# A change to a kernel

A Trainium2 kernel in raw Bass. Each change is traced through the code before it is run; then its result is given, and at the end why.

## The inputs

The reference program's inputs, by name, type and shape:

~~~text
L0_attn_x: float32 [1, 1024, 256]
L0_attn_wq: float32 [256, 256]
L0_attn_wk: float32 [256, 256]
L0_attn_wv: float32 [256, 256]
L0_attn_wo: float32 [256, 256]
L0_ffn_gate_weight: float32 [64, 256]
L0_ffn_w_gate: float32 [64, 256, 96]
L0_ffn_w_up: float32 [64, 256, 96]
L0_ffn_w_down: float32 [64, 96, 256]
~~~

## The kernel

This version passes the check below. Parts that the changes do not touch are left out, as marked.

~~~python
from contextlib import ExitStack
import concourse.bass as bass
from concourse import mybir
F32 = mybir.dt.float32
F32R = mybir.dt.float32r
BF16 = mybir.dt.bfloat16
I32 = mybir.dt.int32
U32 = mybir.dt.uint32
ALU = mybir.AluOpType
ACT = mybir.ActivationFunctionType
AX = mybir.AxisListType
P = 128
N = 1024
D = 256
NT = N // P
DC = D // P
H = 16
DK = D // H
HG = 4
G = H // HG
VW = 32
VC = 20
E = 64
K = 8
I = 96
W_ROW = DC * 2 * I
EXTRA = 32
EXTRA_BITS = 5
CAP = P + EXTRA
EG = 4
NG = E // EG
XR = 272
ID, WEIGHT = D, D + 1
XROWS = N * K + 2 * P
SPILL_UNITS = 2 * P
TURN = 21
SPILL_TURNS = 3
BIG = float(1 << 20)
GBUFS = 4
MASKED = -1.0e30
TAKEN = -3.0e38
EPS = 1e-5
LN_BATCHES = (0, 2, 5, NT)
BOUNDED = "the table is made of experts clamped to E - 1"
B_BANKS, PV_BANK, A_BANKS = (0, 1, 2), 3, (5, 6, 7)
RING, GU_BANKS, X_BANK, EXTRA_BANK = (0, 1, 2), (3, 4, 5), 6, 7
HALF = N // 2
CT = NT // 2
NEG_LAG = 2
LEAD, LEAD_STEPS, LAST_STEPS = 48, 8, 4
WORK = HG * NT * (NT + 1) // 2
PACE = {(0, 0): WORK + 8, (0, 1): WORK + 104, (1, 0): 2 * WORK + 8, (1, 1): 2 * WORK + 72}
STAGE_DMAS = 5
SLOTS = 3
BEFORE_EXPERTS = 2
def a_units(i):
    if i < CT:
        low, width = [], (i + 1) * P
    else:
        low, width = [((j,), 0, HALF, False) for j in range(HG)], (i + 1 - CT) * P
    heads = min(HG, HALF // width)
    return low + [(tuple(range(j, j + heads)), HALF if i >= CT else 0, width, True) for j in range(0, HG, heads)]
def attention_steps():
    return [(c, kt) for c in range(2) for kt in reversed(range((c + 1) * CT))]
STEPS = attention_steps()
NS = len(STEPS)
def span(step):
    c, kt = STEPS[step]
    return c, kt, max(kt * P, c * HALF), (c + 1) * HALF
def attention_order():
    stream = []
    for g in range(G):
        for c in range(2):
            for n, i in enumerate(reversed(range(c * CT, (c + 1) * CT))):
                units = a_units(i)
                for u, (heads, _, width, _) in enumerate(units):
                    stream.append((len(heads) * width // P, [("max", g, i, u)]))
                    if u == NEG_LAG - 1 and n == 0 and (g, c) != (0, 0):
                        stream.append((0, [("neg", g, 0) if c else ("neg", g - 1, 1)]))
    stream.append((0, [("neg", G - 1, 1)]))
    at, taken = {}, [0]
    def fill(key, share):
        here = at[key] = []
        while stream and (taken[0] < share or stream[0][0] == 0):
            work, units = stream.pop(0)
            taken[0] += work
            here += units
        return here
    for step in range(LEAD_STEPS):
        fill((-1, step, 0), LEAD * (step + 1) // LEAD_STEPS)
    done = LEAD
    for g in range(G):
        if g == BEFORE_EXPERTS:
            for m in range(E):
                fill(("experts", m), done + (G * WORK - done) * (m + 2) // E)
        for step, (c, _) in enumerate(STEPS):
            for j in range(HG):
                goal = PACE.get((g, c), G * WORK)
                before = done if c == 0 else PACE.get((g, 0), G * WORK)
                n, of = (step * HG + j, CT * HG) if c == 0 else ((step - CT) * HG + j, NT * HG)
                here = fill((g, step, j), before + (goal - before) * (n + 1) // of)
                if j == 0:
                    here += {(g, 6): [("post", g, 0)], (g, 1): [("post", g - 1, 1)] if g else [],
                             (0, 5): [("table", 0), ("table", 1)],
                             (2, 3): [("attq", 0, 0)], (2, 4): [("outp", 0, 0)], (2, 5): [("outp", 0, 1)],
                             (2, 8): [("attq", 0, 1)], (2, 9): [("outp", 0, 2)], (2, 10): [("outp", 0, 3)],
                             (3, 8): [("attq", 1, 0)], (3, 9): [("outp", 1, 0)], (3, 10): [("outp", 1, 1)],
                             }.get((g, step), [])
        done = PACE.get((g, 1), G * WORK)
    for step, last in enumerate(([], [("post", G - 1, 1)], [("attq", 1, 1)], [("outp", 1, 2), ("outp", 1, 3)])):
        at[(G, step, 0)] = last
    return at
def ring_order():
    order = [("x", 0, 0), ("x", 0, 1)]
    for n in range(NG):
        for p in range(2):
            order += [("x", n + 1, p)] if n + 1 < NG else []
            order += [("y", n, p)]
    return order
def build(nc, x, cos, sin, w_in, w_out, w_gu, w_down, out):
    ctx = ExitStack()
    with ctx:
        def sb(name, shape, dt=F32):
            return ctx.enter_context(nc.sbuf_tensor(name, shape, dt))
        def sem(name):
            return ctx.enter_context(nc.semaphore(name))
        def dram(name, shape, dt=F32):
            return nc.dram_tensor(name, shape, dt).ap()
        WIN = 3 * D + E
        LUMP = 2 * P
        qk_parts = dram("qk_parts", [2 * D, 2, N])
        xd = dram("expert_rows", [XROWS, XR])
        yd = dram("rank_results", [N * K, D])
        x_sb = sb("x_sb", [P, NT, D])
        rows_sb = [sb(f"rows{a}", [P, NT * XR]) for a in range(2)]
        rows, rows_twin = (r[:, :].rearrange("p (t d) -> p t d", d=XR) for r in rows_sb)
        w_out_sb = sb("w_out_sb", [P, DC, D])
        ident = sb("ident", [P, P])
        ones = sb("ones", [P, P])
        ident_b = sb("ident_b", [P, P], BF16)
        ones_b = sb("ones_b", [P, P], BF16)
        zero_b = sb("zero_b", [P, P], BF16)
        before_b = sb("before_b", [P, P], BF16)
        mask_kq = sb("mask_kq", [P, P], BF16)
        fill_b = sb("fill_b", [P, 512], BF16)
        zero = sb("zero", [P, 512])
        part = sb("part", [P, 1])
        stats = sb("stats", [P, NT, 6])
        moments = sb("moments", [P, NT, 2])
        rstd = sb("rstd", [P, NT])
        var_eps = sb("var_eps", [P, NT])
        minus_half = sb("minus_half", [P, NT])
        v_aug = sb("v_aug", [P, NT, H, VC])
        mx = sb("mx", [P, 2, 2, HG, CT])
        mx_low = sb("mx_low", [P, 2, HG, CT])
        neg_hi = sb("neg_hi", [HG * CT, 2, 2, P], F32R)
        neg_lo = sb("neg_lo", [HG * CT, 2, 2, P], F32R)
        att_raw = sb("att_raw", [P, N])
        rec = sb("rec", [P, 4, HG])
        att = sb("att", [P, NT, D])
        routing = sb("routing", [P, 3, NT * E])
        logits, slot_map, weight_map = (routing[:, a, :].rearrange("p (t e) -> p t e", e=E) for a in range(3))
        top_v = sb("top_v", [P, NT, K])
        chosen = sb("chosen", [P, NT, E], BF16)
        top_s = sb("top_s", [P, NT])
        top_r = sb("top_r", [P, NT])
        slot_f = sb("slot_f", [P, NT, K])
        slot_i = sb("slot_i", [P, NT, K], I32)
        expert_at = sb("expert_at", [P, E])
        hi_f = sb("hi_f", [P, NT, K])
        lo_f = sb("lo_f", [P, NT, K])
        at_i = sb("at_i", [P, NT, K], I32)
        at_f = sb("at_f", [P, NT, K])
        meta = sb("meta", [P, NT, K, 2])
        cnt = sb("cnt", [P, E])
        c_end = sb("c_end", [P, E])
        first_row = sb("first_row", [P, E])
        first_i = sb("first_i", [1, E], I32)
        part_i = sb("part_i", [P, 2], I32)
        lane = sb("lane", [P, 2])
        lane_f = sb("lane_f", [P, 1])
        drop = sb("drop", [P, NG, EG + 1])
        drop_spill = sb("drop_spill", [P, SPILL_UNITS // EG])
        drop_now = sb("drop_now", [P, 1])
        dst = sb("dst", [P, 4, EG + 1], I32)
        w_slot = sb("w_slot", [P, 4, EG + 1])
        n_i = sb("n_i", [P, 2, E], I32)
        n_e = sb("n_e", [P, E])
        vectors = sb("vectors", [P, 4, E])
        columns = sb("columns", [P, 4])
        unit_at = sb("unit_at", [P, SPILL_UNITS])
        steps_f = sb("steps_f", [P, SPILL_TURNS])
        steps_i = sb("steps_i", [P, 1], I32)
        att_flat = att[:, :, :].rearrange("p t d -> p (t d)")
        spread = att_flat[:, 0:3 * SPILL_UNITS]
        inside = att_flat[:, 3 * SPILL_UNITS:4 * SPILL_UNITS]
        rest = att_flat[:, 4 * SPILL_UNITS:5 * SPILL_UNITS]
        picked = att_flat[:, 5 * SPILL_UNITS:6 * SPILL_UNITS].rearrange("p (v e) -> p v e", e=E)
        table_e = att_flat[0:1, 6 * SPILL_UNITS:7 * SPILL_UNITS].bitcast(I32)
        table_gi = routing[0:1, :, :].rearrange("p a n -> p (a n)")[:, 0:3 * SPILL_UNITS].bitcast(I32).rearrange("p (u a) -> p u a", a=3)
        y_sum = rows_sb[1][:, 0:D]
        attT_first = rows_sb[0][:, 0:N]
        attT = rows_sb[0][:, N:2 * N]
        front = ExitStack()
        def front_sb(name, shape, dt=F32):
            return front.enter_context(nc.sbuf_tensor(name, shape, dt))
        cos_sb = front_sb("cos_sb", [P, NT, DK])
        sin_sb = front_sb("sin_sb", [P, NT, DK])
        w_in_sb = front_sb("w_in_sb", [P, DC, WIN])
        xnT = front_sb("xnT", [P, DC, N])
        rope_c = front_sb("rope_c", [P, 2, 2 * D])
        rope_s = front_sb("rope_s", [P, 2, 2 * D])
        qk_rot = front_sb("qk_rot", [P, 2, 2 * D])
        front.close()
        probs = sb("probs", [P, 4, HG, HALF])
        probs_flat = probs[:, :, :, :].rearrange("p b h n -> p (b h n)")
        g_first = sb("gate_up_first", [P, EG * W_ROW])
        at = [EG * W_ROW, EG * D, (EG + 1) * XR]
        wgu = [g_first[:, :], probs_flat[:, 0:at[0]]]
        wdn = [rows_sb[0][:, 0:EG * D], probs_flat[:, at[0]:at[0] + at[1]]]
        xe = [rows_sb[1][:, 0:(EG + 1) * XR], probs_flat[:, at[0] + at[1]:sum(at)]]
        xe = [b.rearrange("p (e d) -> p e d", d=XR) for b in xe]
        key_at, key_hi, key_lo, key_rest = (att_flat[:, a * NT * E:(a + 1) * NT * E].rearrange("p (t e) -> p t e", e=E)
                                            for a in range(4))
        slot0 = [sb("qz0", [P, 2, HG, HALF], F32R), sb("kz0", [P, 2, HG, HALF], F32R)]
        second = ExitStack()
        slot1 = [second.enter_context(nc.sbuf_tensor(name, [P, 2, HG, HALF], F32R)) for name in ("qz1", "kz1")]
        second.close()
        work = sb("work", [P, 2 * 2 * HG * HALF])
        xT_size, y_size = EG * DC * CAP, EG * D
        xT = [work[:, b * xT_size:(b + 1) * xT_size].rearrange("p (e c n) -> p e c n", e=EG, c=DC) for b in range(2)]
        y_at = 2 * xT_size
        y_sb = [work[:, y_at + b * y_size:y_at + (b + 1) * y_size] for b in range(2)]
        yx_at = y_at + 2 * y_size
        yx_sb = [work[:, yx_at + b * D:yx_at + (b + 1) * D] for b in range(2)]
        h_at = yx_at + 2 * D
        def hidden_part(n):
            return work[0:I, h_at + n * CAP:h_at + (n + 1) * CAP]
# ... lines 239 to 243 left out
        part_hi = third.enter_context(nc.sbuf_tensor("part_hi", [P, 2, 4, LUMP], F32R))
        part_lo = third.enter_context(nc.sbuf_tensor("part_lo", [P, 2, 4, LUMP], F32R))
# ... lines 246 to 249 left out
        ps = ctx.enter_context(nc.psum_tensor("ps", [P, 8, 512], F32))
# ... lines 251 to 324 left out
        s_ysc = [sem(f"results_scattered{b}") for b in range(2)]
        s_sX = sem("spill_transposed")
        s_sXe = sem("spill_xT_ready")
        s_sgu = sem("spill_gate_up")
        s_sth = sem("spill_tanh")
        s_ssg = sem("spill_silu")
        s_sh = sem("spill_hidden")
        s_sdn = sem("spill_down")
        s_sye = sem("spill_result")
        s_ssc = sem("spill_results_scattered")
        s_sbeg = sem("spill_scatter_begun")
        s_all = sem("all_results_scattered")
        s_sdst = sem("spill_addressed")
        s_g = [sem(f"results_gathered{b}") for b in range(GBUFS)]
        s_sum = sem("ranks_summed")
        s_comb = sem("token_tile_combined")
        s_out = sem("stored")
        CONSTS = 12
        SPILL_LOADS = 16 * 3 * EG
        CLEARS = (4, 4, 2)
        a_at = attention_order()
        a_order = [unit for units in a_at.values() for unit in units]
        a_no = {unit: n for n, unit in enumerate(a_order)}
        places = list(a_at)
        a_before = sum(len(a_at[key]) for key in places[:places.index(("experts", 0))])
        a_after = a_before + sum(len(a_at[("experts", m)]) for m in range(E))
        neg_order = [unit[1:] for unit in a_order if unit[0] == "neg"]
        negs_before = sum(unit[0] == "neg" for unit in a_order[:a_before])
        negs_of = [[unit[1:] for m in range(n * EG, (n + 1) * EG) for unit in a_at[("experts", m)] if unit[0] == "neg"]
                   for n in range(NG)]
        bank_of = [X_BANK if a_before <= n < a_after else A_BANKS[n % len(A_BANKS)] for n in range(len(a_order))]
        ring = ring_order()
        ring_no = {turn: n for n, turn in enumerate(ring)}
        def a_bank(unit):
            return ps[:, bank_of[a_no[unit]], :]
        def b_no(g, step, j):
            return (g * NS + step) * HG + j
        def head_rows(tile, g, j, tile_no, rows_):
            c, t = divmod(tile_no, CT)
            return tile[g % SLOTS][0:rows_, c, j, t * P:(t + 1) * P]
        def ring_bank(kind, n, p):
            return ps[:, RING[ring_no[(kind, n, p)] % len(RING)], :]
        def wait_ring(eng, kind, n, p):
            turn = ring_no[(kind, n, p)] - len(RING)
            if turn >= 0:
                was, m, q = ring[turn]
                eng.wait_ge(s_Xe[q], m + 1) if was == "x" else eng.wait_ge(s_ye, 2 * m + q + 1)
        def gate_up_bank(m):
            return ps[0:I, GU_BANKS[m % len(GU_BANKS)], :]
        def token_half(tile, c, row=64):
            return tile[row:P, c, :, :].rearrange("p h n -> p (h n)")
        def loop_groups(eng, more, body):
            with eng.Fori(1, SPILL_TURNS + 1) as turn:
                with eng.If(turn <= more):
                    with eng.Fori(0, TURN) as u:
                        body(turn * TURN + u + (1 - TURN))
        def load_more(eng):
            return eng.value_load(steps_i[0:1, 0:1], min_val=0, max_val=SPILL_TURNS)
        block = ctx.enter_context(nc.Block())
        @block.sync
        def _(sp):
            xv = x.rearrange("(t p) d -> t p d", p=P)
            w_in_rows = w_in.rearrange("(c p) n -> p c n", p=P)
            for t in range(NT):
                sp.dma_start(x_sb[:, t, :], xv[t]).then_inc(s_x[t], 16)
                if t == 1:
                    sp.dma_start(w_in_sb[:, :, 0:2 * D], w_in_rows[:, :, 0:2 * D]).then_inc(s_wqk, 16)
                    sp.dma_start(w_in_sb[:, :, 2 * D:WIN], w_in_rows[:, :, 2 * D:WIN]).then_inc(s_wload, 16)
            sp.dma_start(w_out_sb[:, :, :], w_out.rearrange("(c p) n -> p c n", p=P)).then_inc(s_wload, 16)
            def store_parts(m):
                for w, (tile, ready) in enumerate(((part_hi, s_hi), (part_lo, s_lo))):
                    sp.wait_ge(ready, 2 * m + 2)
                    sp.dma_start(qk_parts[:, w, :].rearrange("(b p) n -> p b n", p=P)[:, :, m * LUMP:(m + 1) * LUMP],
                                 tile[:, m % 2, :, :].bitcast(F32)).then_inc(s_parts[m % 2], 16)
            def stage(g, c):
                n = slice(c * HALF, (c + 1) * HALF)
                f = D + g * HG * DK
                sp.wait_ge(s_clear[g % SLOTS], CLEARS[g % SLOTS])
                parts = qk_parts[f:f + HG * DK, :, n]
                for r, step, src in ((0, 1, parts), (32, 2, parts[:, 1:2]), (33, 2, parts[:, 0:1])):
                    sp.dma_start(kz[g % SLOTS][r:r // 32 * 32 + 32:step, c, :, :].bitcast(F32),
                                 src.rearrange("(j f) w n -> (f w) j n", j=HG)).then_inc(s_staged[g % SLOTS][c], 16)
                f = g * HG * DK
                for r in (0, 32):
                    sp.dma_start(qz[g % SLOTS][r:r + 2 * DK, c, :, :].bitcast(F32),
                                 qk_parts[f:f + HG * DK, :, n].rearrange("(j f) w n -> (f w) j n", j=HG),
                                 ).then_inc(s_staged[g % SLOTS][c], 16)
            def place_negmax(g, c):
                sp.wait_ge(s_neg, neg_order.index((g, c)) + 1)
                for r, src in ((96, neg_hi), (97, neg_lo)):
                    sp.dma_start(qz[g % SLOTS][r:r + 1, c, :, :].bitcast(F32).rearrange("o h (i q) -> o (h i) q", q=P),
                                 src[:, g % 2, c, :].bitcast(F32)).then_inc(s_negd[g % SLOTS][c], 16)
            for m in range(NT // 2):
                store_parts(m)
                if m == 1:
                    for b in range(2):
                        sp.wait_ge(s_parts[b], 32)
                    stage(0, 0)
            for b in range(2):
                sp.wait_ge(s_parts[b], 64)
            stage(0, 1)
            stage(1, 0)
            stage(1, 1)
            def load_gate_up(n):
                sp.dma_start(wgu[n % 2], w_gu[n].rearrange("p e w -> p (e w)")).then_inc(s_wg[n % 2], 16)
            def load_down(n):
                sp.dma_start(wdn[n % 2][0:I, :], w_down[n].rearrange("i e d -> i (e d)")).then_inc(s_wd[n % 2], 16)
            def registers(table, top):
                _, v = nc.values_load_multi_w_load_instructions(
                    table, engines=[mybir.EngineType.SP], min_val=0, max_val=top,
                    skip_runtime_bounds_check_because=BOUNDED)
                return v
            def load_rows(n):
                b = n % 2
                at = registers(first_i[0:1, n * EG:(n + 1) * EG], N * K)
                for e in range(EG):
                    sp.dma_start(xe[b][:, e, :], xd[bass.ds(at[e], P), :]).then_inc(s_xm[b], 16)
                for e in range(EG):
                    sp.dma_start(xe[b][e * EXTRA:(e + 1) * EXTRA, EG, :],
                                 xd[bass.ds(at[e] + P, EXTRA), :]).then_inc(s_xx[b], 16)
            def stage_last():
                sp.wait_ge(s_bp, b_no(0, NS - 1, HG - 1) + 1)
                stage(3, 0)
                stage(3, 1)
            place_negmax(*neg_order[0])
            load_gate_up(0)
            place_negmax(*neg_order[1])
            stage(2, 0)
            stage(2, 1)
            for g, c in neg_order[2:negs_before]:
                place_negmax(g, c)
            stage_last()
            for a in range(2):
                sp.wait_ge(s_scat[a], 16 * NT * K // 2)
            sp.wait_ge(s_first, 1)
            sp.wait_ge(s_filled, 16)
            load_rows(0)
            load_down(0)
            sp.wait_ge(s_pv, BEFORE_EXPERTS * NS)
            load_rows(1)
            load_gate_up(1)
            load_down(1)
            def load_spill(s):
                v = registers(table_gi[0:1, bass.ds(s * EG, EG), :], N * K)
                for e in range(EG):
                    n, i = (nc.s_assert_within(v[3 * e + a], 0, top, skip_runtime_bounds_check_because=BOUNDED)
                            for a, top in ((0, NG - 1), (1, EG - 1)))
                    sp.dma_start(wgu[0][:, e * W_ROW:(e + 1) * W_ROW],
                                 w_gu[bass.ds(n, 1), :, bass.ds(i, 1), :].rearrange("a p b w -> (a p) (b w)"),
                                 ).then_inc(s_spill, 16)
                    sp.dma_start(wdn[0][0:I, e * D:(e + 1) * D],
                                 w_down[bass.ds(n, 1), :, bass.ds(i, 1), :].rearrange("a p b w -> (a p) (b w)"),
                                 ).then_inc(s_spill, 16)
                    sp.dma_start(xe[0][e * EXTRA:(e + 1) * EXTRA, EG, :],
                                 xd[bass.ds(v[3 * e + 2], EXTRA), :]).then_inc(s_spill, 16)
            for n in range(NG):
                sp.wait_ge(s_gu, EG * (n + 1))
                if n + 2 < NG:
                    load_gate_up(n + 2)
                if n == 0:
                    sp.wait_ge(s_X, 2)
                    sp.wait_ge(s_Xx, 1)
                    sp.wait_ge(s_dst, 2)
                    load_rows(2)
                if n + 1 < NG:
                    sp.wait_ge(s_X, 2 * n + 4)
                    sp.wait_ge(s_Xx, n + 2)
                    sp.wait_ge(s_dst, 2 * n + 4)
                if n + 3 < NG:
                    load_rows(n + 3)
                sp.wait_ge(s_dn, 2 * n + 2)
                sp.wait_ge(s_dnx, n + 1)
                if n + 2 < NG:
                    load_down(n + 2)
                if n == NG - 2:
                    sp.wait_ge(s_table, 2)
                    load_spill(0)
                for g, c in negs_of[n]:
                    place_negmax(g, c)
            more = load_more(sp)
            def spill_group(s):
                sp.wait_ge(s_ssc, s * 16)
                sp.dma_start(drop_now[:, 0:1], drop_spill[:, bass.ds(s, 1)]).then_inc(s_spill, 16)
                load_spill(s)
            loop_groups(sp, more, spill_group)
            for b in range(2):
                sp.wait_ge(s_ysc[b], 16 * (EG + 1) * NG // 2)
            sp.wait_ge(s_ssc, more * (16 * TURN) + 16)
            sp.sem_inc(s_all, 1)
            for t in range(NT):
                sp.wait_ge(s_res, NT // 2 + t // 2 + 1)
                sp.wait_ge(s_comb, t + 1)
                sp.dma_start(out.rearrange("(t p) d -> t p d", p=P)[t], x_sb[:, t, :]).then_inc(s_out, 16)
            sp.wait_ge(s_out, 16 * NT)
        @block.gpsimd
        def _(pool):
            chained = [0]
            def link(ins):
                chained[0] += 1
                ins.then_inc(s_pchain, 1)
                pool.wait_ge(s_pchain, chained[0])
            pool.memset(zero[:, :], 0.0).then_inc(s_zero, 1)
            link(pool.memset(ident[:, :], 0.0))
            pool.affine_select(out=ident[:, :], in_=ident[:, :], compare_op=ALU.not_equal, fill=1.0, base=0,
                               pattern=[[-1, P]], channel_multiplier=1).then_inc(s_ident, 1)
            link(pool.memset(minus_half[:, :], -0.5))
            def spare_keys(b, w):
                pool.memset(token_half(kz[b], w, 0).bitcast(F32), 1.0).then_inc(s_clear[b], 1)
            def spare_queries(b, w):
                pool.memset(token_half(qz[b], w, 0).bitcast(F32), 0.0).then_inc(s_clear[b], 1)
            spare_keys(0, 0)
            for n, (lo, hi) in enumerate(zip(LN_BATCHES, LN_BATCHES[1:])):
                pool.wait_ge(s_var, hi)
                pool.tensor_tensor(rstd[:, lo:hi], var_eps[:, lo:hi], minus_half[:, lo:hi], ALU.pow).then_inc(s_rstd, 1)
                if n == 0:
                    spare_keys(0, 1)
                    pool.memset(ones[:, :], 1.0).then_inc(s_ones, 1)
            def constants(n):
                if n == 0:
                    link(pool.memset(ident_b[:, :], 0.0))
                    pool.affine_select(out=ident_b[:, :], in_=ident_b[:, :], compare_op=ALU.not_equal, fill=1.0, base=0,
                                       pattern=[[-1, P]], channel_multiplier=1).then_inc(s_const, 1)
                    pool.memset(ones_b[:, :], 1.0).then_inc(s_const, 1)
                    pool.memset(zero_b[:, :], 0.0).then_inc(s_const, 1)
                if n == 1:
                    link(pool.memset(before_b[:, :], 1.0))
                    pool.affine_select(out=before_b[:, :], in_=before_b[:, :], compare_op=ALU.is_gt, fill=0.0, base=0,
                                       pattern=[[1, P]], channel_multiplier=-1).then_inc(s_const, 1)
                if n == 2:
                    link(pool.memset(mask_kq[:, :], 0.0))
                    pool.affine_select(out=mask_kq[:, :], in_=mask_kq[:, :], compare_op=ALU.is_ge, fill=MASKED, base=0,
                                       pattern=[[1, P]], channel_multiplier=-1).then_inc(s_const, 1)
                if n == 3:
                    pool.memset(fill_b[:, :], 0.0).then_inc(s_const, 1)
                if n == 4:
                    pool.iota(part[:, :], [[0, 1]], base=0, channel_multiplier=1,
                              allow_small_or_imprecise_dtypes=True).then_inc(s_const, 1)
                    pool.iota(part_i[:, 0:1], [[0, 1]], base=0, channel_multiplier=1).then_inc(s_const, 1)
                    pool.iota(expert_at[:, :], [[4, E]], base=4, channel_multiplier=0,
                              allow_small_or_imprecise_dtypes=True).then_inc(s_const, 1)
                    pool.iota(unit_at[:, :], [[EXTRA, SPILL_UNITS]], base=0, channel_multiplier=0,
                              allow_small_or_imprecise_dtypes=True).then_inc(s_const, 1)
                    pool.iota(meta[:, :, :, 0], [[P * K, NT], [1, K]], base=0, channel_multiplier=K,
                              allow_small_or_imprecise_dtypes=True).then_inc(s_const, 1)
                if n == 6:
                    for copy in (rows, rows_twin):
                        pool.memset(copy[:, :, D:XR], 0.0).then_inc(s_pad, 1)
                if n == 5 and VC > DK + 1:
                    link(pool.memset(v_aug[:, :, :, DK + 1:VC], 0.0))
                if n == 5:
                    pool.memset(v_aug[:, :, :, DK:DK + 1], 1.0).then_inc(s_const, 1)
            for t in range(NT):
                pool.wait_ge(s_rope, 3 * (t + 1))
                if t >= 2:
                    pool.wait_ge(s_qkT, t - 1)
                pool.tensor_tensor(qk_rot[:, t % 2, :], rope_c[:, t % 2, :], rope_s[:, t % 2, :],
                                   ALU.add).then_inc(s_rot, 1)
                constants(t)
            for w in range(2):
                spare_keys(1, w)
                spare_queries(1, w)
            by_expert_at = expert_at[:, :].rearrange("p (a e) -> p a e", a=1).to_broadcast([P, NT, E])
# ... lines 587 to 608 left out
            def scatter(source, at, signal):
                pool.indirect_dma_start(yd[:, :], bass.IndirectOffsetOnAxis(ap=at, axis=0), source, None,
                                        bounds_check=N * K - 1, oob_is_err=False).then_inc(signal, 16)
# ... lines 612 to 620 left out
            def spill_group(s):
                pool.wait_ge(s_sye, s + 1)
                pool.sem_inc(s_sbeg, 1)
                scatter(yx_sb[0], dst[:, 0, EG:EG + 1], s_ssc)
# ... lines 625 to 636 left out
        def _(act):
# ... lines 638 to 640 left out
            def zeros(lo, hi, n):
                return zero[lo:hi, :].rearrange("p (a n) -> p a n", a=1).to_broadcast([hi - lo, n, 512])
            act.dma_start(xd[N * K:XROWS, :].rearrange("(a p) d -> p a d", p=P),
                          zero[:, 0:XR].rearrange("p (a n) -> p a n", a=1).to_broadcast([P, 2, XR])).then_inc(s_filled, 16)
            def spare_queries(b, w):
                act.activation(token_half(qz[b], w).rearrange("p (a n) -> p a n", n=512), zeros(64, P, HG),
                               ACT.Copy).then_inc(s_clear[b], 1)
            spare_queries(0, 0)
            spare_queries(0, 1)
            def xT_out(t):
                act.wait_ge(s_xT, t + 1)
                act.activation(xnT[:, :, t * P:(t + 1) * P],
                               ps[:, t % 2, 0:DC * P].rearrange("p (c n) -> p c n", n=P), ACT.Copy).then_inc(s_xTe, 1)
            def v_out(t):
                act.wait_ge(s_projv, t + 1)
                bank = ps[:, 4 + t % 2, :]
                act.activation(logits[:, t, :], bank[:, D:D + E], ACT.Copy)
                act.activation(v_aug[:, t, :, 0:DK], bank[:, 0:D].rearrange("p (h c) -> p h c", c=DK),
                               ACT.Copy).then_inc(s_vlog, 1)
            def hi_out(t):
                m = t // 2
                act.wait_ge(s_qkT, t + 1)
                if m >= 2:
                    act.wait_ge(s_parts[m % 2], 32 * (m // 2))
                act.activation(part_hi[:, m % 2, :, t % 2 * P:(t % 2 + 1) * P],
                               ps[:, 6 + t % 2, :].rearrange("p (b n) -> p b n", n=P), ACT.Copy).then_inc(s_hi, 1)
# ... lines 667 to 683 left out
            def exps(g, step, j):
                _, _, lo, hi = span(step)
                turn = g * NS + step
                if turn >= 4:
                    act.wait_ge(s_pv, turn - 3)
                n = b_no(g, step, j)
                act.wait_ge(s_bp, n + 1)
                here = slice(lo % HALF, (hi - 1) % HALF + 1)
                act.activation(probs[:, turn % 4, j, here], ps[:, B_BANKS[n % len(B_BANKS)], here],
                               ACT.Exp, scale=DK ** -0.5).then_inc(s_be, 1)
            def att_out(g, c):
                act.wait_ge(s_pv, g * NS + (CT if c == 0 else NS))
                if g >= 1:
                    act.wait_ge(s_ap, a_no[("post", g - 1, c)] + 1)
                act.activation(att_raw[:, c * HALF:(c + 1) * HALF], ps[:, PV_BANK + c, :], ACT.Copy).then_inc(s_acc, 1)
            def tanh(m):
                act.wait_ge(s_gu, m + 1)
                act.activation(th[m % 3], gate_up_bank(m)[:, 0:CAP], ACT.Tanh, scale=0.5).then_inc(s_th, 1)
            def xT_pair(n):
                act.wait_ge(s_X, n * 2 + 1)
                if n >= 2:
                    act.wait_ge(s_gu, EG * (n - 1))
                act.activation(xT[n % 2][:, 0:2, :, 0:P],
                               ring_bank("x", n, 0).rearrange("p (e c n) -> p e c n", e=2, c=DC),
                               ACT.Copy).then_inc(s_Xe[0], 1)
# ... lines 709 to 721 left out
            def spare_result(n):
                act.wait_ge(s_dnx, n + 1)
                act.activation(yx_sb[n % 2], ps[:, EXTRA_BANK, D:2 * D], ACT.Copy,
                               scale=w_slot[:, n % 4, EG:EG + 1]).then_inc(s_yxe, 1)
# ... lines 726 to 751 left out
            for g in range(G):
                if g == BEFORE_EXPERTS:
                    att_out(g - 1, 1)
                    experts()
                for step in range(NS):
                    for j in range(HG):
                        exps(g, step, j)
                    if step == CT:
                        att_out(g, 0)
                    if g > 0 and step == 0 and g != BEFORE_EXPERTS:
                        att_out(g - 1, 1)
            att_out(G - 1, 1)
        @block.tensor
        def _(pe):
            def x_transpose(t):
                pe.wait_ge(s_xn, t + 1)
                if t >= 2:
                    pe.wait_ge(s_xTe, t - 1)
                for c in range(DC):
                    last = pe.transpose(ps[:, t % 2, c * P:(c + 1) * P], rows[:, t, c * P:(c + 1) * P], ident[:, :])
                last.then_inc(s_xT, 1)
            def project(t):
                pe.wait_ge(s_xTe, t + 1)
                if t >= 2:
                    pe.wait_ge(s_rope, 3 * (t - 1))
                for c in range(DC):
                    last = pe.matmul(ps[:, 2 + t % 2, 0:2 * D], xnT[:, c, t * P:(t + 1) * P],
                                     w_in_sb[:, c, 0:2 * D], start=(c == 0), stop=(c == DC - 1))
                last.then_inc(s_proj, 1)
            def project_v(t):
                if t >= 2:
                    pe.wait_ge(s_vlog, t - 1)
                for c in range(DC):
                    last = pe.matmul(ps[:, 4 + t % 2, 0:WIN - 2 * D], xnT[:, c, t * P:(t + 1) * P],
                                     w_in_sb[:, c, 2 * D:WIN], start=(c == 0), stop=(c == DC - 1))
                last.then_inc(s_projv, 1)
            def qk_transpose(t):
                pe.wait_ge(s_rot, t + 1)
                if t >= 2:
                    pe.wait_ge(s_lo, t - 1)
                for b in range(4):
                    last = pe.transpose(ps[:, 6 + t % 2, b * P:(b + 1) * P], qk_rot[:, t % 2, b * P:(b + 1) * P],
                                        ident[:, :])
                last.then_inc(s_qkT, 1)
# ... lines 796 to 809 left out
            def counts():
                pe.wait_ge(s_chosen, 1)
                for t in range(NT):
                    pe.matmul(ps[:, 3, 0:E], ones_b[:, :], chosen[:, t, :], start=(t == 0), stop=(t == NT - 1))
                for t in range(NT):
                    for s in range(t + 1):
                        last = pe.matmul(ps[:, 4, t * E:(t + 1) * E], before_b[:, :] if s == t else ones_b[:, :],
                                         chosen[:, s, :], start=(s == 0), stop=(s == t))
                last.then_inc(s_cnt, 1)
            counts()
            pe.wait_ge(s_lo, NT)
            def a_free(unit):
                n = a_no[unit]
                same_bank = [m for m in range(n) if bank_of[m] == bank_of[n]]
                if same_bank:
                    pe.wait_ge(s_ad, same_bank[-1] + 1)
                return a_bank(unit)
# ... lines 827 to 841 left out
            def neg_transpose(g, c):
                bank = a_free(("neg", g, c))
                if c == 1:
                    pe.wait_ge(s_mx, g + 1)
                else:
                    pe.wait_ge(s_ad, a_no[("max", g, 0, 0)] + 1)
                pe.transpose(bank[0:HG * CT, 0:P], mx[:, g % 2, c, :, :].rearrange("p h i -> p (h i)"),
                             ident[:, :]).then_inc(s_ap, 1)
# ... lines 850 to 875 left out
            def post(g, q):
                bank = a_free(("post", g, q))
                pe.wait_ge(s_acc, 2 * g + q + 1)
                for t in range(4):
                    last = pe.transpose(bank[:, t * P:(t + 1) * P], att_raw[:, (4 * q + t) * P:(4 * q + t + 1) * P],
                                        ident[:, :])
                last.then_inc(s_ap, 1)
            def spread_columns(q):
                bank = a_free(("table", q))
                pe.wait_ge(s_ones, 1)
                pe.wait_ge(s_spread, 1)
                lo, hi = ((0, 2 * SPILL_UNITS), (2 * SPILL_UNITS, 3 * SPILL_UNITS))[q]
                pe.matmul(bank[:, 0:hi - lo], ones[:, :], spread[:, lo:hi], start=True, stop=True).then_inc(s_ap, 1)
            def att_transposes(h, q):
                bank = a_free(("attq", h, q))
                pe.wait_ge(s_att, 2 * (2 * h + 1) + q + 1)
                for t in range(CT):
                    last = pe.transpose(bank[:, t * P:(t + 1) * P], att[:, q * CT + t, h * P:(h + 1) * P], ident[:, :])
                last.then_inc(s_ap, 1)
            def out_pair(h, m):
                bank = a_free(("outp", h, m))
                pe.wait_ge(s_ad, a_no[("attq", h, m // 2)] + 1)
                for t in (2 * m, 2 * m + 1):
                    last = pe.matmul(bank[:, t % 2 * D:(t % 2 + 1) * D], (attT_first, attT)[h][:, t * P:(t + 1) * P],
                                     w_out_sb[:, h, :], start=True, stop=True)
                last.then_inc(s_ap, 1)
# ... lines 902 to 911 left out
            def transpose_spare(n):
                pe.wait_ge(s_xx[n % 2], 16 * EG * (n // 2 + 1))
                if n >= 2:
                    pe.wait_ge(s_yxe, n - 1)
                for c in range(DC):
                    last = pe.transpose(ps[:, EXTRA_BANK, c * P:(c + 1) * P],
                                        xe[n % 2][:, EG, c * P:(c + 1) * P], ident[:, :])
                last.then_inc(s_Xx, 1)
# ... lines 920 to 936 left out
            def down(n, p):
                pe.wait_ge(s_h, n * EG + 2 * p + 2)
                wait_ring(pe, "y", n, p)
                bank = ring_bank("y", n, p)
                for e in range(2):
                    last = pe.matmul(bank[:, e * D:(e + 1) * D], hh[2 * p + e][:, 0:P],
                                     wdn[n % 2][0:I, (2 * p + e) * D:(2 * p + e + 1) * D], start=True, stop=True)
                last.then_inc(s_dn, 1)
            def spare_down(n):
                pe.wait_ge(s_Xxe, min(n + 2, NG))
                for e in range(EG):
                    last = pe.matmul(ps[EXTRA * e:EXTRA * (e + 1), EXTRA_BANK, D:2 * D], hh[e][:, P:CAP],
                                     wdn[n % 2][0:I, e * D:(e + 1) * D], start=True, stop=True, skip_group_check=True)
                last.then_inc(s_dnx, 1)
# ... lines 951 to 976 left out
            def experts():
# ... lines 978 to 980 left out
                transpose_spare(0)
                pe.wait_ge(s_acc, 2 * BEFORE_EXPERTS)
                for n in range(NG):
                    for m in range(n * EG, (n + 1) * EG):
# ... lines 985 to 1002 left out
            make = {"max": max_scores, "neg": neg_transpose, "post": post, "table": spread_columns,
                    "attq": att_transposes, "outp": out_pair}
            pv_turns = [(g, step) for g in range(G) for step in range(NS)]
            for g, step, j in (key for key in places if key[0] != "experts"):
                if (g, step, j) == (BEFORE_EXPERTS, 0, 0):
                    pv(g - 1, NS - 1)
                    experts()
# ... lines 1010 to 1015 left out
                for kind, *what in a_at[(g, step, j)]:
                    make[kind](*what)
                if 0 <= g < G and j == 1 and (g, step) not in ((0, 0), (BEFORE_EXPERTS, 0)):
                    pv(*pv_turns[g * NS + step - 1])
                if (g, step) == (G, 0):
                    pv(G - 1, NS - 1)
        @block.vector
        def _(dve):
            chained = [0]
            def link(ins):
                chained[0] += 1
                ins.then_inc(s_vchain, 1)
                dve.wait_ge(s_vchain, chained[0])
            def measure(t):
                dve.wait_ge(s_x[t], 16)
                link(dve.bn_stats(stats[:, t, :], x_sb[:, t, :]))
                link(dve.bn_aggr(moments[:, t, :], stats[:, t, :]))
                dve.tensor_scalar(var_eps[:, t:t + 1], moments[:, t, 1:2], EPS, None, ALU.add).then_inc(s_var, 1)
            def normalise(t):
                dve.wait_ge(s_rstd, sum(t >= border for border in LN_BATCHES))
                dve.tensor_scalar(rows[:, t, 0:D], x_sb[:, t, :], moments[:, t, 0:1], rstd[:, t:t + 1],
                                  ALU.subtract, ALU.mult).then_inc(s_xn, 1)
# ... lines 1038 to 1043 left out
                def table(tab):
                    return tab[:, t, :].rearrange("p (a c) -> p a c", a=1).to_broadcast([P, heads, DK])
# ... lines 1046 to 1050 left out
            def lo_out(t):
                m = t // 2
                dve.wait_ge(s_hi, t + 1)
                if m >= 2:
                    dve.wait_ge(s_parts[m % 2], 32 * (m // 2))
                here = slice(t % 2 * P, (t % 2 + 1) * P)
                dve.tensor_tensor(part_lo[:, m % 2, :, here], ps[:, 6 + t % 2, :].rearrange("p (b n) -> p b n", n=P),
                                  part_hi[:, m % 2, :, here].bitcast(F32), ALU.subtract).then_inc(s_lo, 1)
            def top(t):
                dve.wait_ge(s_vlog, t + 1)
                dve.max(top_v[:, t, :], logits[:, t, :]).then_inc(s_top, 1)
            def replace(t):
                dve.wait_ge(s_top, t + 1)
                dve.match_replace(slot_map[:, t, :], top_v[:, t, :], logits[:, t, :], TAKEN).then_inc(s_rep, 1)
# ... lines 1065 to 1084 left out
            def by_expert(vector):
                return vector[:, :].rearrange("p (a e) -> p a e", a=1).to_broadcast([P, NT, E])
# ... lines 1087 to 1157 left out
            def spill_units():
                link(dve.tensor_tensor(picked, vectors[:, :, :], ident[:, 0:E].rearrange("p (a e) -> p a e", a=1)
                                       .to_broadcast([P, 4, E]), ALU.mult))
                link(dve.tensor_reduce(columns[:, :], picked, AX.X, ALU.add))
                link(dve.tensor_scalar(rest, unit_at[:, :], columns[:, 1:2], None, ALU.is_ge))
                link(dve.scalar_tensor_tensor(inside, unit_at[:, :], columns[:, 0:1], rest, ALU.is_ge, ALU.subtract))
                for a, column in enumerate((part[:, 0:1], columns[:, 2:3], columns[:, 3:4])):
                    last = dve.tensor_scalar(spread[:, a * SPILL_UNITS:(a + 1) * SPILL_UNITS], inside, column, None, ALU.mult)
                last.then_inc(s_spread, 1)
# ... lines 1167 to 1179 left out
                        r = slice(e * EXTRA, (e + 1) * EXTRA)
                        link(dve.tensor_scalar(drop_spill[r, :], rest[r, e::EG], lane[r, 0:1], BIG, ALU.is_le, ALU.mult))
                    link(dve.tensor_copy(drop_now[:, :], drop_spill[:, 0:1]))
                    dve.sem_inc(s_table, 1)
                dve.wait_ge(s_table, q + 1)
                dve.sem_inc(s_ad, 1)
            def use_max(g, i, u):
                unit = ("max", g, i, u)
                heads, _, width, diagonal = a_units(i)[u]
                bank = a_bank(unit)[:, 0:len(heads) * width].rearrange("p (h n) -> p h n", n=width)
                here = slice(heads[0], heads[-1] + 1)
                dve.wait_ge(s_ap, a_no[unit] + 1)
                best = mx[:, g % 2, i // CT, here, i % CT] if diagonal else mx_low[:, g % 2, here, i % CT]
                dve.tensor_reduce(best, bank, AX.X, ALU.max).then_inc(s_ad, 1)
                if i == CT and u == len(a_units(i)) - 1:
                    dve.wait_ge(s_ad, a_no[unit] + 1)
                    dve.tensor_tensor(mx[:, g % 2, 1, :, :], mx[:, g % 2, 1, :, :], mx_low[:, g % 2, :, :],
                                      ALU.max).then_inc(s_mx, 1)
            def use_neg(g, c):
                unit = ("neg", g, c)
                dve.wait_ge(s_ap, a_no[unit] + 1)
                bank = a_bank(unit)[0:HG * CT, 0:P]
                link(dve.tensor_scalar(neg_hi[:, g % 2, c, :], bank, -1.0, None, ALU.mult))
                dve.scalar_tensor_tensor(neg_lo[:, g % 2, c, :], bank, -1.0, neg_hi[:, g % 2, c, :].bitcast(F32),
                                         ALU.mult, ALU.subtract).then_inc(s_neg, 1)
                dve.wait_ge(s_neg, neg_order.index((g, c)) + 1)
                dve.sem_inc(s_ad, 1)
            def use_post(g, q):
                unit = ("post", g, q)
                dve.wait_ge(s_ap, a_no[unit] + 1)
                bank = a_bank(unit).rearrange("p (t h c) -> p t h c", h=HG, c=VW)
                link(dve.reciprocal(rec[:, :, :].rearrange("p t (h a) -> p t h a", a=1), bank[:, :, :, DK:DK + 1]))
                dve.tensor_tensor(
                    att[:, 4 * q:4 * q + 4, g * HG * DK:(g + 1) * HG * DK].rearrange("p t (h c) -> p t h c", c=DK),
                    bank[:, :, :, 0:DK],
                    rec[:, :, :].rearrange("p t (h a) -> p t h a", a=1).to_broadcast([P, 4, HG, DK]),
                    ALU.mult).then_inc(s_att, 1)
                dve.wait_ge(s_att, 2 * g + q + 1)
                dve.sem_inc(s_ad, 1)
            def use_attq(h, q):
                unit = ("attq", h, q)
                if (h, q) == (0, 0):
                    dve.wait_ge(s_scat[0], 16 * NT * K // 2)
                dve.wait_ge(s_ap, a_no[unit] + 1)
                dve.tensor_copy((attT_first, attT)[h][:, q * HALF:(q + 1) * HALF], a_bank(unit)).then_inc(s_ad, 1)
            def use_outp(h, m):
                unit = ("outp", h, m)
                dve.wait_ge(s_ap, a_no[unit] + 1)
                two = x_sb[:, 2 * m:2 * m + 2, :].rearrange("p t d -> p (t d)")
                dve.tensor_tensor(two, a_bank(unit), two, ALU.add).then_inc(s_res, 1)
                residuals[0] += 1
                dve.wait_ge(s_res, residuals[0])
                dve.sem_inc(s_ad, 1)
            residuals = [0]
            def hidden(m):
                dve.wait_ge(s_th, m + 1)
                if m >= EG:
                    dve.wait_ge(s_dn, 2 * (m // EG - 1) + m % EG // 2 + 1)
                    dve.wait_ge(s_dnx, m // EG)
                bank = gate_up_bank(m)
                dve.scalar_tensor_tensor(sg[m % 2], th[m % 3], 1.0, bank[:, 0:CAP], ALU.add, ALU.mult).then_inc(s_sg, 1)
                dve.wait_ge(s_sg, m + 1)
                dve.tensor_tensor(hh[m % EG], sg[m % 2], bank[:, CAP:2 * CAP], ALU.mult).then_inc(s_h, 1)
            def xT_pair(n):
                dve.wait_ge(s_X, n * 2 + 2)
                if n >= 2:
                    dve.wait_ge(s_gu, EG * (n - 1))
                dve.tensor_copy(xT[n % 2][:, 2:4, :, 0:P], ring_bank("x", n, 1)
                                .rearrange("p (e c n) -> p e c n", e=2, c=DC)).then_inc(s_Xe[1], 1)
            def xT_spare(n):
                dve.wait_ge(s_Xx, n + 1)
                if n >= 2:
                    dve.wait_ge(s_gu, EG * (n - 1))
                dve.tensor_copy(xT[n % 2][:, :, :, P:CAP].rearrange("p e c n -> p c e n"),
                                ps[:, EXTRA_BANK, 0:D].rearrange("p (c e n) -> p c e n", c=DC, e=EG)).then_inc(s_Xxe, 1)
            def address(n):
                if n == 0:
                    dve.wait_ge(s_drop, EG + 1)
                dve.wait_ge(s_xm[n % 2], 16 * EG * (n // 2 + 1))
                dve.wait_ge(s_xx[n % 2], 16 * EG * (n // 2 + 1))
                if n >= 4:
                    dve.wait_ge(s_ysc[n % 2], 16 * (EG + 1) * (n // 2 - 1))
                dve.tensor_tensor(dst[:, n % 4, :], xe[n % 2][:, :, ID], drop[:, n, :], ALU.add).then_inc(s_dst, 1)
                dve.tensor_copy(w_slot[:, n % 4, :], xe[n % 2][:, :, WEIGHT]).then_inc(s_dst, 1)
            def spill_group(s):
                dve.wait_ge(s_sX, s + 1)
                dve.tensor_copy(xT[0][:, :, :, P:CAP].rearrange("p e c n -> p c e n"),
                                ps[:, EXTRA_BANK, 0:D].rearrange("p (c e n) -> p c e n", c=DC, e=EG)).then_inc(s_sXe, 1)
                if isinstance(s, int):
                    dve.wait_ge(s_spill, SPILL_LOADS)
                    dve.wait_ge(s_ysc[0], 16 * (EG + 1) * NG // 2)
                else:
                    dve.wait_ge(s_spill, s * (SPILL_LOADS + 16) + SPILL_LOADS)
                    dve.wait_ge(s_ssc, s * 16)
                dve.tensor_tensor(dst[:, 0, EG:EG + 1], xe[0][:, EG, ID:ID + 1], drop_now[:, :], ALU.add).then_inc(s_sdst, 1)
                dve.tensor_copy(w_slot[:, 0, EG:EG + 1], xe[0][:, EG, WEIGHT:WEIGHT + 1]).then_inc(s_sdst, 1)
                dve.wait_ge(s_sth, s + 1)
                bank = ps[0:I, GU_BANKS[0], 0:2 * EG * EXTRA].rearrange("p (e w n) -> p e w n", e=EG, w=2)
                if isinstance(s, int):
                    dve.wait_ge(s_dnx, NG)
                dve.scalar_tensor_tensor(spill_sg, spill_th, 1.0, bank[:, :, 0, :], ALU.add, ALU.mult).then_inc(s_ssg, 1)
                dve.wait_ge(s_ssg, s + 1)
                dve.tensor_tensor(spill_h, spill_sg, bank[:, :, 1, :], ALU.mult).then_inc(s_sh, 1)
            def experts():
                address(0)
                xT_pair(0)
                xT_spare(0)
                for n in range(NG):
                    for m in range(n * EG, (n + 1) * EG):
                        hidden(m)
                        for kind, *what in a_at[("experts", m)]:
                            use[kind](*what)
                    if n + 1 < NG:
                        address(n + 1)
                        xT_spare(n + 1)
                        xT_pair(n + 1)
                spill_group(0)
                dve.wait_ge(s_table, 2)
                more = load_more(dve)
                loop_groups(dve, more, spill_group)
            def combine(t):
                dve.wait_ge(s_g[t % GBUFS], 16 * (t // GBUFS + 1))
                ranks = gathered[t % GBUFS]
                for half in (K // 2, K // 4):
                    link(dve.tensor_tensor(ranks[:, 0:half, :], ranks[:, 0:half, :], ranks[:, half:2 * half, :], ALU.add))
                dve.tensor_tensor(y_sum, ranks[:, 0, :], ranks[:, 1, :], ALU.add).then_inc(s_sum, 1)
                dve.wait_ge(s_sum, t + 1)
                dve.tensor_tensor(x_sb[:, t, :], x_sb[:, t, :], y_sum, ALU.add).then_inc(s_comb, 1)
                dve.wait_ge(s_comb, t + 1)
            prepare = {(0, 2): drops, (0, 3): spill_counts, (0, 4): spill_units}
            combine_at = {(2, 7): 0, (2, 9): 1, (2, 11): 2, (3, 2): 3, (3, 4): 4, (3, 6): 5, (3, 8): 6, (3, 10): 7}
            use = {"attq": use_attq, "outp": use_outp, "table": tables, "max": use_max, "neg": use_neg, "post": use_post}
            for g, step, j in (key for key in places if key[0] != "experts"):
                if (g, step, j) == (BEFORE_EXPERTS, 0, 0):
                    experts()
                for kind, *what in a_at[(g, step, j)]:
                    use[kind](*what)
                if j == HG - 1 and (g, step) in prepare:
                    prepare[(g, step)]()
                if j == HG - 1 and (g, step) in combine_at:
                    combine(combine_at[(g, step)])
def kernel(**inputs):
    import numpy as np
    import concourse.bacc as bacc
    from concourse.bass_utils import run_bass_kernel_spmd
    f32 = np.float32
    inv = (f32(10000.0) ** (-(np.arange(0, DK, 2, dtype=f32) / f32(DK)))).astype(f32)
    ang = (np.arange(N, dtype=f32)[:, None] * inv).astype(f32)
    cos = np.repeat(np.cos(ang), 2, axis=1).astype(f32)
    sin = np.repeat(np.sin(ang), 2, axis=1).astype(f32) * np.tile(np.array([-1, 1], f32), DK // 2)
    def by_tile(a):
        return np.ascontiguousarray(a.reshape(NT, P, DK).transpose(1, 0, 2))
    a = {k: np.asarray(v) for k, v in inputs.items()}
    w_in = np.concatenate([a["L0_attn_wq"].T, a["L0_attn_wk"].T, a["L0_attn_wv"].T, a["L0_ffn_gate_weight"].T], 1)
    gu = np.concatenate([a["L0_ffn_w_gate"], a["L0_ffn_w_up"]], 2)
    gu = gu.reshape(NG, EG, DC, P, 2 * I).transpose(0, 3, 1, 2, 4).reshape(NG, P, EG, DC * 2 * I)
    down = a["L0_ffn_w_down"].reshape(NG, EG, I, D).transpose(0, 2, 1, 3)
    arrays = {
        "x": a["L0_attn_x"].reshape(N, D), "cos": by_tile(cos), "sin": by_tile(sin), "w_in": w_in,
        "w_out": a["L0_attn_wo"].T, "w_gu": gu, "w_down": down,
    }
    arrays = {k: np.ascontiguousarray(v) for k, v in arrays.items()}
    nc = bacc.Bacc("TRN2", target_bir_lowering=False, num_devices=1)
    args = [nc.dram_tensor(k, v.shape, mybir.dt.from_np(v.dtype), kind="ExternalInput").ap() for k, v in arrays.items()]
    out = nc.dram_tensor("out", (N, D), F32, kind="ExternalOutput").ap()
    build(nc, *args, out)
    r = run_bass_kernel_spmd(nc, [arrays], core_ids=[0])
    return r.results[0]["out"].reshape(1, N, D)
~~~

## The check

Each version is built for the chip and then run in the instruction-level simulator with its race detector on. The run must end, and the outputs must be finite and agree with the reference within bounds. A version can fail by a data race, a semaphore race, a deadlock, NaN or inf, wrong values, a read of memory that it has not written, or a refusal by the build. The simulator fills memory that was never written with NaN and refuses most reads of bytes that still belong to an earlier tile.

## Change 1, to the kernel above

~~~diff
--- before.py
+++ after.py
@@ -49,10 +49,11 @@
 NEG_LAG = 2
 LEAD, LEAD_STEPS, LAST_STEPS = 48, 8, 4
 WORK = HG * NT * (NT + 1) // 2
-PACE = {(0, 0): WORK + 8, (0, 1): WORK + 104, (1, 0): 2 * WORK + 8, (1, 1): 2 * WORK + 72}
+PACE = {(0, 0): WORK + 8, (0, 1): WORK + 104, (1, 0): 2 * WORK + 8, (1, 1): 2 * WORK + 104, (2, 0): 3 * WORK + 8,
+        (2, 1): 3 * WORK + 56}
 STAGE_DMAS = 5
 SLOTS = 3
-BEFORE_EXPERTS = 2
+BEFORE_EXPERTS = 3
 def a_units(i):
     if i < CT:
         low, width = [], (i + 1) * P
@@ -102,8 +103,8 @@
                 if j == 0:
                     here += {(g, 6): [("post", g, 0)], (g, 1): [("post", g - 1, 1)] if g else [],
                              (0, 5): [("table", 0), ("table", 1)],
-                             (2, 3): [("attq", 0, 0)], (2, 4): [("outp", 0, 0)], (2, 5): [("outp", 0, 1)],
-                             (2, 8): [("attq", 0, 1)], (2, 9): [("outp", 0, 2)], (2, 10): [("outp", 0, 3)],
+                             (3, 2): [("attq", 0, 0)], (3, 3): [("outp", 0, 0)], (3, 4): [("outp", 0, 1), ("attq", 0, 1)],
+                             (3, 5): [("outp", 0, 2)], (3, 7): [("outp", 0, 3)],
                              (3, 8): [("attq", 1, 0)], (3, 9): [("outp", 1, 0)], (3, 10): [("outp", 1, 1)],
                              }.get((g, step), [])
         done = PACE.get((g, 1), G * WORK)
@@ -1307,7 +1308,7 @@
                 dve.tensor_tensor(x_sb[:, t, :], x_sb[:, t, :], y_sum, ALU.add).then_inc(s_comb, 1)
                 dve.wait_ge(s_comb, t + 1)
             prepare = {(0, 2): drops, (0, 3): spill_counts, (0, 4): spill_units}
-            combine_at = {(2, 7): 0, (2, 9): 1, (2, 11): 2, (3, 2): 3, (3, 4): 4, (3, 6): 5, (3, 8): 6, (3, 10): 7}
+            combine_at = {(3, 4): 0, (3, 5): 1, (3, 6): 2, (3, 7): 3, (3, 8): 4, (3, 9): 5, (3, 10): 6, (3, 11): 7}
             use = {"attq": use_attq, "outp": use_outp, "table": tables, "max": use_max, "neg": use_neg, "post": use_post}
             for g, step, j in (key for key in places if key[0] != "experts"):
                 if (g, step, j) == (BEFORE_EXPERTS, 0, 0):
~~~

### Trace

1. The diff, hunk by hunk.
 - `PACE` gets `(1, 1): 2 * WORK + 104`, `(2, 0): 3 * WORK + 8` and `(2, 1): 3 * WORK + 56`. This moves `max` and `neg` units in the shared A stream, and with them `a_no`, `bank_of` and `negs_before`.
 - `BEFORE_EXPERTS` goes from 2 to 3. This touches the expert phase on PE, ACT and DVE, the SP wait on `s_pv`, `a_before`, and `X_BANK` use.
 - The `attq`/`outp` units of half 0 move from g=2 to g=3 (banks 5 to 7, `attT_first`, `x_sb`).
 - `combine_at` moves wholly into g=3 (`y_sum`, `x_sb`, `s_comb`).

2. Stream sizes. `WORK` = 4*8*9/2 = 144. Per group, c=0 has i=3..0 with 4*(4+3+2+1) = 40 units of work. c=1 has 64 low plus 40 diagonal = 104, so 144 in total. Group 3 starts at 432. `neg (2,1)` stands after two units of i=3 of group 3, each of work 4, so at 440. `neg (3,0)` stands after two low units of c=1, at 432+40+8 = 480.

3. How many negs precede the experts? In the passing version `done` is 2*144+72 = 360. The negs up to (2,0), at 288+48 = 336, are taken, so `negs_before` = 5. Group 3's maxima begin at 432, inside the experts. In the new version the end of g=2 is 432+56 = 488, so (2,1) at 440 and (3,0) at 480 are both taken and `negs_before` = 7.

4. SP's order with these numbers. It issues `stage(0, *)`, `stage(1, *)`, `place_negmax(0,0)`, `place_negmax(0,1)` and `stage(2, *)`. Then `for g, c in neg_order[2:negs_before]` runs (1,0), (1,1), (2,0), (2,1), (3,0). Only after that loop comes `stage_last()`, which holds `stage(3, 0)` and `stage(3, 1)`. In the passing version the loop stopped at (2,0), whose transpose needs maxima of groups 0 to 2 only, all staged.

5. First trips: (1,0), (1,1) and (2,0) wait for `s_neg` 3, 4 and 5. Their stream prefixes contain maxima of groups up to 2, and `stage(2, *)` is already issued. These close.

6. Question: can `place_negmax(2,1)` ever pass? It waits `s_neg` >= `neg_order.index((2,1)) + 1` = 6. That increment is in `use_neg(2,1)` on DVE, after `dve.wait_ge(s_ap, a_no[unit] + 1)`. PE must therefore have issued `neg_transpose(2,1)`. PE walks `places` in order, and the stream puts `max (3,3,0)` and `max (3,3,1)` before it. In g=2, c=0, the share is 392 + 48*(n+1)//16, which exceeds 432 at n+1=14 (434), so PE meets `max (3,3,0)` at step 3, j=1.

7. What do those maxima need? Group 3 uses slot 3 % 3 = 0, and its keys and queries reach `kz[0]`, `qz[0]` only by `stage(3, 0)`, whose five DMAs add 80 to `s_staged[0][0]`. The body of `max_scores` is left out, so its wait is not visible. `s_staged` is the completion signal made for this hand-over, and the Trainium skill orders a reader behind a DMA by the completion semaphore only. If PE waits for group 3's second round, 160, only 80 exists: SP sits in `place_negmax(2,1)` and will not issue the stage.

8. The cycle is SP at `s_neg` >= 6, DVE at `s_ap`, PE at the staging of group 3, and SP's later `stage(3, 0)`. Does another queue stage group 3? The printed ACT and Pool parts show no such load, and `stage_last` is its only printed caller. `stage_last`'s own wait, `s_bp` >= 48, is long met, so it does not help. The loop is closed on any schedule.

9. Remaining places. `attT_first` overlaps `wdn[0]`, but `use_attq(0,0)` follows the experts on DVE and waits `s_ap` from a PE that has left `down`. `load_rows(1)` and the loads into `probs` wait `s_pv` >= 36, all PV turns of g=0..2. PE waits `s_acc` >= 6 before reusing banks 3 and 4. These close.

10. `outp (0,1)` at (3,4) waits for `attq (0,0)`, and `outp (0,2)` at (3,5) for `attq (0,1)`, queued just before. `combine` 0 to 7 stays in order within (3,4) to (3,11). Neither place fails, and neither is reached.

11. Weighing: the certain fault is the circular wait through `neg_order[2:negs_before]` ahead of `stage_last()`. A missing wait in the unseen `max_scores` would make it stale data instead, but reuse of slot 0 makes the wait likely. The forecast is that the kernel hangs in g=2, before the experts.

Verdict before the run: it deadlocks (chance of passing: 4 in 100).

### Result

The version deadlocked.

~~~text
DeadlockException: Deadlock detected!
simulate(): machine quiescent with 10 timeline(s) still parked — deadlock:
  Core 0: PE waits for SP, SP waits for DVE, DVE waits for PE.
  The program has branches, so an instruction said to be still to come may never run.
  Core 0: PE is stuck at I-4313 (EventSemaphore, just before kernel.py:836): heads_staged00 (Sem136) is 80 and must be >= 160. SP I-143 (DMACopy, kernel.py:406) would add 16, but comes 5 instructions after I-136, where SP is stuck; 4 more instructions would add to it.
  Core 0: SP is stuck at I-136 (DMACopy, kernel.py:416): negmax_ready (Sem145) is 5 and must be >= 6. DVE I-6418 (TensorScalarPtr, kernel.py:1204) would add 1, but comes 3 instructions after I-6412, where DVE is stuck; 2 more instructions would add to it.
  Core 0: DVE is stuck at I-6412 (TensorReduce, kernel.py:1194): a_unit_made (Sem142) is 125 and must be >= 126. PE I-4315 (Matmult, kernel.py:840) would add 1, but comes 2 instructions after I-4313, where PE is stuck; 56 more instructions would add to it.
  Core 0: ACT is stuck at I-2592 (Activation, kernel.py:693): scores_made (Sem152) is 110 and must be >= 111. PE I-4323 (Matmult, ker
~~~

## Trying a fix

Steps 6 to 8 found it: SP I-136 holds `negmax_ready` at 5 of 6, so `heads_staged00` stays 80 below PE's 160 and `a_unit_made` 125 below DVE's 126. `stage_last()` has to precede (2,1); after (2,0) it delays no earlier neg.

~~~diff
--- before.py
+++ after.py
@@ -453,7 +453,10 @@
             stage(2, 0)
             stage(2, 1)
-            for g, c in neg_order[2:negs_before]:
+            staged_at = neg_order.index((SLOTS - 1, 1))
+            for g, c in neg_order[2:staged_at]:
                 place_negmax(g, c)
             stage_last()
+            for g, c in neg_order[staged_at:negs_before]:
+                place_negmax(g, c)
             for a in range(2):
                 sp.wait_ge(s_scat[a], 16 * NT * K // 2)
~~~

SP now issues (1,0), (1,1), (2,0), then both stages of group 3, then (2,1) and (3,0). The first three need maxima of groups 0 to 2 only, and `s_bp` >= 48 still protects slot 0, so the cycle opens. The order of writes to any one row of slot 0 is unchanged. The remaining risk is a left-out wait or buffer that assumes two groups before the experts; the printed bounds follow `BEFORE_EXPERTS`, so it weighs little. Chance of passing: 85 in 100.

The patched version passed the check.

The run confirms that the kernel ends and agrees with the reference in the simulator; the patched version was not run on a chip. The patch cures the fault: SP issues group 3's loads before it waits for a neg that stands behind group 3's maxima. It adds no wait and gives up no part of the change. The new `PACE` values, `attq`/`outp` places and `combine_at` passed together, none tested alone. The printed code shows no other place to mend.

## Why change 1 failed

The rule comes from the code: one queue issues in program order, and a wait blocks what follows. In the passing kernel the loop over negs ended at (2, 0), and group 3's maxima ran in the experts, after `stage_last()`, so no neg ahead of that call depended on it. A chip would hang too, since the debugging page names unsatisfiable semaphore waits as a cause of hangs.

The trace in hindsight. The forecast was right, and by the real cause. Steps 4 and 6 decided it: `stage_last()` comes only after the loop that holds (2,1), and the stream puts `max (3,3,0)`, met at step 3, j=1, before `neg (2,1)`. The message agrees: `scores_made` 110 is b_no(2, 3, 1) + 1, and 114 maxima, 5 negs, 4 posts and 2 tables come before that unit, so DVE waits for a count of 126. Step 7 rested on the left-out `max_scores`; the message settles it with "is 80 and must be >= 160". The places of steps 9 and 10 lie beyond the hang in this version; the patched version shows no failure there in the simulator.

To carry over. When a pacing table or phase border moves units of a later group ahead of a phase, recount which waits a DMA queue's loop now holds, and check that none depends on a load issued later on that same queue.
